# A change to a kernel

A Trainium2 kernel in Tile. Each change is traced through the code before it is run; then its result is given, and at the end why.

## The inputs

The reference program's inputs, by name, type and shape:

~~~text
x: float32 [3125, 128]
src: int32 [100000]
dst: int32 [100000]
edge_type_8: int32 [100000]
L0_gnn_W1: float32 [128, 128]
L0_gnn_b1: float32 [128]
L0_gnn_g1: float32 [128]
L0_gnn_beta1: float32 [128]
L0_gnn_W2: float32 [128, 128]
L0_gnn_b2: float32 [128]
L0_gnn_g2: float32 [128]
L0_gnn_beta2: float32 [128]
L0_gnn_W3: float32 [128, 128]
L0_gnn_b3: float32 [128]
L0_gnn_g3: float32 [128]
L0_gnn_beta3: float32 [128]
L1_gnn_W: float32 [128, 128]
L1_gnn_b: float32 [128]
L2_gnn_eps: float32 [1]
L2_gnn_W1: float32 [128, 128]
L2_gnn_b1: float32 [128]
L2_gnn_g1: float32 [128]
L2_gnn_beta1: float32 [128]
L2_gnn_W2: float32 [128, 128]
L2_gnn_b2: float32 [128]
L2_gnn_g2: float32 [128]
L2_gnn_beta2: float32 [128]
L3_gnn_W1: float32 [8, 128, 256]
L3_gnn_root1: float32 [128, 256]
L3_gnn_b1: float32 [256]
L3_gnn_W2: float32 [8, 256, 128]
L3_gnn_root2: float32 [256, 128]
L3_gnn_b2: float32 [128]
~~~

## The kernel

This version passes the check below. Parts that the changes do not touch are left out, as marked.

~~~python
from contextlib import ExitStack
import concourse.bass as bass
import concourse.tile as tile
from concourse import mybir
from concourse.masks import make_identity
from concourse._compat import with_exitstack
F32 = mybir.dt.float32
BF = mybir.dt.bfloat16
I32 = mybir.dt.int32
F32R = mybir.dt.float32r
U8 = mybir.dt.uint8
U16 = mybir.dt.uint16
# ... lines 13 to 16 left out
DRAM = bass.MemoryType.DRAM
WAIT = mybir.DependencyInfo(mybir.DependencyClass.Sync, mybir.DependencyReason.DATA)
P = 128
D = 128
N = 3125
NB = 25
NP = NB * P
R = 8
RM = 6
# ... lines 26 to 35 left out
SPAN = ((0, 13), (13, 25))
HMAX = 13
def cols(m0, nb):
    return slice(m0 * P, (m0 + nb) * P)
def bcast(ap, n):
    return bass.AP(tensor=ap.tensor, offset=ap.offset, ap=[[0, P], [1, n]])
CH = ((0, 4), (4, 3), (7, 4), (11, 3), (14, 4), (18, 3), (21, 4))
SB = 13
NC2 = 2 * SB
SL = 64
HL = 49 * 64
ND = 14
NG = NB - ND
GT = [34] * (NG - 1) + [15]
GM = 34
GW = 24
PU = 16
def first(t):
    return min(max(4 * t - 8, 0), P - GW)
@with_exitstack
def listed(ctx: ExitStack, tc: tile.TileContext, p: dict, out: bass.AP, bad):
    nc = tc.nc
    const = ctx.enter_context(tc.tile_pool(name="f_const", bufs=1))
    small = ctx.enter_context(tc.tile_pool(name="f_small", bufs=2))
    dram = ctx.enter_context(tc.tile_pool(name="f_dram", bufs=1, space=DRAM))
    ident = const.tile([P, P], F32, name="ident")
    make_identity(nc, ident)
    identb = const.tile([P, P], BF, name="identb")
    nc.vector.tensor_copy(identb, ident)
    onesb = const.tile([P, 1], BF, name="onesb")
    nc.vector.memset(onesb, 1.0)
    ones = const.tile([P, P], F32, name="ones")
    nc.vector.memset(ones, 1.0)
    eps_ln = const.tile([P, 1], F32, name="eps_ln")
    nc.vector.memset(eps_ln, EPS)
    def column(name, n=1):
        t = const.tile([P, n], F32, name=f"c_{name}")
        with nc.allow_non_contiguous_dma(reason="a bias"):
            nc.scalar.dma_start(t, p[name].rearrange("(n p) -> p n", p=P))
        return t
    pk = dram.tile([E + GM * P, 1], I32, name="pk")
# ... lines 77 to 83 stand in the diff
    ht_d = dram.tile([R * NP, 3 * D], BF, name="ht_d")
    xa = const.tile([P, NB, D], F32, name="xa")
    iota2 = const.tile([P, R * NB, 2], BF, name="iota2")
    nc.gpsimd.iota(iota2, pattern=[[1, R * NB], [0, 2]], base=1, channel_multiplier=0,
                   allow_small_or_imprecise_dtypes=True)
    gkey = const.tile([P, NG, GM], BF, name="gkey")
    gsrc = [const.tile([P, NG, GM], I32, name=f"gsrc{i}") for i in range(2)]
    def normalise(y, v, nb, shared=False):
        st = small.tile([P, 4, 6], F32, name="st")
        mv = small.tile([P, 4, 2], F32, name="mv")
        for i in range(nb):
            nc.vector.bn_stats(st[:, i, :], v[:, i, :])
            nc.vector.bn_aggr(mv[:, i, :], st[:, i, :])
        rs = small.tile([P, 4], F32, name="rs")
        nc.scalar.activation(rs[:, :nb], mv[:, :nb, 1], AF.Sqrt, bias=eps_ln, scale=1.0)
        nc.vector.reciprocal(rs[:, :nb], rs[:, :nb])
        if shared:
            ng = small.tile([P, 4], F32, name="ng")
            nc.vector.scalar_tensor_tensor(ng[:, :nb], mv[:, :nb, 0], -1.0, rs[:, :nb],
                                           op0=OP.mult, op1=OP.mult)
        for i in range(nb):
            if shared and i % 2 == 0:
                nc.scalar.activation(y[:, i, :], v[:, i, :], AF.Identity, bias=ng[:, i : i + 1],
                                     scale=rs[:, i : i + 1])
                continue
            nc.vector.tensor_scalar(
                y[:, i, :], v[:, i, :], mv[:, i, 0:1], rs[:, i : i + 1],
                op0=OP.subtract, op1=OP.mult,
            )
    def over_rows(row, n):
# ... lines 114 to 116 left out
    with tc.tile_pool(name="f_bg", bufs=1) as bg, tc.tile_pool(
        name="f_ps", bufs=1, space=PSUM
    ) as psum:
        up = bg.tile([P, 1], F32, name="up")
        nc.vector.memset(up[:SL], 1.0)
        nc.vector.memset(up[SL:], 256.0)
        kT = bg.tile([P, SB, 3, P], BF, name="kT")
        kq = bg.tile([P, SB, P], BF, name="kq")
        begin = bg.tile([P, SB, 2], F32, name="begin")
        def one_hot(o, key, b, u, width, of=None):
            j0 = (b % 2) * 64 + u * PU
            k = kT[:, b // 2, key, j0 : j0 + PU].rearrange("p (j i) -> p j i", i=2)
# ... lines 129 to 132 left out
        with tc.tile_pool(name="f_t1", bufs=1) as t1:
            ei = [t1.tile([EP, ET], I32, name=f"e_{n}") for n in ("dst", "src", "edge_type_8")]
            for t, name in zip(ei, ("dst", "src", "edge_type_8")):
# ... lines 136 to 140 left out
            nc.gpsimd.iota(nid, pattern=[[2 * P, SB], [1, 2]], base=0, channel_multiplier=2,
# ... lines 142 to 158 left out
            nc.scalar.copy(smb, t[:, :500])
# ... lines 160 to 169 left out
            def search(s):
# ... lines 171 to 174 left out
                own = slice(2 * s, 2 * s + 2)
# ... lines 176 to 189 left out
            def keys(s):
                own = slice(2 * s, 2 * s + 2)
# ... lines 192 to 207 left out
                for k, src in ((kb[:, 0, :], f[0]), (kb[:, 1, :], f[1]), (kq[:, s, :], qf)):
                    nc.vector.scalar_tensor_tensor(
                        k.rearrange("p (h t) -> p h t", h=2), src, 1.0, v, op0=OP.add, op1=OP.mult
                    )
                t = psum.tile([P, 1024], BF, name="mi", tag="mi", bufs=2)
                for i, k in enumerate((kb[:, 0, :], kb[:, 1, :], kq[:, s, :])):
                    nc.tensor.transpose(t[:, cols(i, 1)], k, identb)
                nc.scalar.copy(kT[:, s], t[:, : 3 * P].rearrange("p (k c) -> p k c", k=3))
            row = [psum.tile([P, 512], F32, name="acc", tag="acc", bufs=2) for _ in range(2)]
            indp = t1.tile([P, NB, 4], F32, name="indp")
            def total(b):
                at = t1.tile([P, NB, P], BF, name="at", bufs=2)
                for u in range(64 // PU):
# ... lines 221 to 228 left out
                    nc.scalar.copy(
# ... lines 230 to 235 left out
                for i, (m0, nb) in enumerate(((0, 7), (7, 6), (13, 6), (19, 6))):
# ... lines 237 to 250 left out
            for s in range(SB):
                if s + 2 < SB:
                    search(s + 2)
                if s + 1 < SB:
# ... lines 255 to 259 left out
            for g in range(2):
# ... lines 261 to 263 left out
                for i in range(4 * g, min(7, 4 * g + 4)):
                    q, w = 32 * (i % 4), min(512, NP - 512 * i)
                    nc.scalar.copy(rs[q : q + 1, :w], row[g][q : q + 1, :w])
                for c in range(4):
                    nc.tensor.transpose(t[:, cols(c, 1)], rs[:, cols(c, 1)], ident)
# ... lines 269 to 278 left out
            at0 = t1.tile([P, 2, SB], F32, name="at0")
            for i in range(2):
                nc.vector.tensor_scalar(at0[:, i], fine.rearrange("p (s h) -> p s h", h=2)[:, :, 0],
                                        ident[:, 64 * i : 64 * i + 1], None, op0=OP.mult)
            t = psum.tile([P, 512], F32, name="mi", tag="mi", bufs=2)
            nc.tensor.matmul(t[:, :NC2], ones, at0.rearrange("p i s -> p (i s)"), start=True, stop=True)
            nc.scalar.copy(begin, t[:, :NC2].rearrange("p (i s) -> p s i", i=2))
# ... lines 286 to 290 left out
        def relations():
            cnt = bg.tile([P, NC2, R + 1], F32, name="cnt")
            nc.vector.memset(cnt[:, :, R], 0.0)
            for r in range(R):
                ge = bg.tile([P, SB * P], BF, name="ge")
# ... lines 296 to 298 left out
            inv = bg.tile([P, SB, 2, R], F32, name="inv")
            c4 = cnt.rearrange("p (s h) r -> p s h r", h=2)
            nc.vector.tensor_sub(inv, c4[:, :, :, :R], c4[:, :, :, 1:])
            nc.vector.tensor_scalar(inv, inv, 1.0, None, op0=OP.max)
            nc.vector.reciprocal(inv, inv)
            it = bg.tile([R * SB, P, 2], F32, name="it")
            for h in range(2):
                t = psum.tile([P, 512], F32, name="mi", tag="mi", bufs=2)
                iv = bg.tile([P, R, SB], F32, name="iv", bufs=1)
                nc.vector.tensor_copy(iv, inv[:, :, h].rearrange("p s r -> p r s"))
                nc.tensor.transpose(t[: R * SB, :P], iv.rearrange("p r s -> p (r s)"), ident)
                nc.scalar.copy(it[:, :, h], t[: R * SB, :P])
            nc.gpsimd.dma_start(inv_d[:], it.rearrange("p c h -> p (c h)"))
            nc.gpsimd.dma_start(inv_n.rearrange("(s p h) r -> p s (h r)", p=P, h=2),
                                inv.rearrange("p s h r -> p s (h r)"))
            yield
            lines = bg.tile([P, 1], F32, name="lines")
            nc.gpsimd.iota(lines, pattern=[[0, 1]], base=0, channel_multiplier=P,
                           allow_small_or_imprecise_dtypes=True)
            gi = bg.tile([P, SB, 2], I32, name="gi")
            nc.vector.tensor_scalar(gi, begin, lines, None, op0=OP.add)
            ge, gd = [bg.tile([GM, NG, P], I32, name=n, tag="rb", bufs=2) for n in ("gedge", "gdst")]
            for g in range(NG):
                b = ND + g
# ... lines 323 to 333 left out
            gd = bg.tile([P, NG, GM], F32, name="gd")
            gt = bg.tile([P, NG, GM], I32, name="gt")
            for o, a in ((gd, gf[0]), (gt, gf[1])):
                t = psum.tile([P, 512], F32, name="mi", tag="mi", bufs=2)
                for g in range(NG):
                    nc.tensor.transpose(t[:, g * GM : (g + 1) * GM], a[:, g, :], ident[:GM, :GM])
                nc.scalar.copy(o, t[:, : NG * GM].rearrange("p (g t) -> p g t", t=GM))
                yield
            gy = bg.tile([P, NG, GM], I32, name="gy")
# ... lines 343 to 346 left out
            gw = bg.tile([P, NG, GM], F32, name="gw")
            gb = bg.tile([P, NG, GM], F32, name="gb")
            nc.gpsimd.iota(gw, pattern=[[0, NG], [4, GM]], base=-8, channel_multiplier=0,
                           allow_small_or_imprecise_dtypes=True)
            nc.gpsimd.iota(gb, pattern=[[P, NG], [0, GM]], base=ND * P, channel_multiplier=0,
                           allow_small_or_imprecise_dtypes=True)
            nc.vector.tensor_scalar(gw, gw, 0.0, float(P - GW), op0=OP.max, op1=OP.min)
            nc.vector.tensor_add(gw, gw, gb)
            nc.vector.tensor_sub(gd, gd, gw)
            nc.vector.tensor_scalar(gw, gd, 0.0, None, op0=OP.is_ge)
            nc.vector.scalar_tensor_tensor(gw, gd, float(GW), gw, op0=OP.is_lt, op1=OP.mult)
            nc.vector.scalar_tensor_tensor(gd, gd, float(R), gy, op0=OP.mult, op1=OP.add)
            nc.vector.scalar_tensor_tensor(gkey, gd, 1.0, gw, op0=OP.add, op1=OP.mult)
            nc.vector.memset(gw[:, NG - 1, GT[-1] :], 0.0)
            gs = bg.tile([P, 1], F32, name="gs")
            nc.vector.tensor_reduce(gs, gw, axis=AX.XY, op=OP.add)
            t = psum.tile([P, 512], F32, name="mi", tag="mi", bufs=2)
            nc.tensor.matmul(t[:, :1], ones, gs, start=True, stop=True)
            nc.vector.tensor_add(gs, t[:, :1], begin[:, ND // 2, ND % 2 : ND % 2 + 1])
            bad2 = bg.tile([P, 1], I32, name="bad2")
            nc.vector.tensor_scalar(bad2, gs, float(E), None, op0=OP.not_equal)
            nc.vector.tensor_tensor(bad, bad, bad2, op=OP.max)
            yield
            def hots(b, u):
                lo = bg.tile([P, PU // 2, P, 2], BF, name="rlo", bufs=2)
                one_hot(lo, 0, b, u, P)
                flat = lo.rearrange("p a c i -> p (a c i)")
                nc.vector.tensor_scalar(flat, flat, up, None, op0=OP.mult)
                hq = bg.tile([P, PU // 2, R * NB, 2], BF, name="rhq", bufs=2)
                one_hot(hq, 2, b, u, R * NB)
                return lo, hq
            units = [(b, u) for b in range(ND) for u in range(64 // PU)]
            nxt = hots(*units[0])
            rb = None
            n = 0
            for i, (b, u) in enumerate(units):
                lo, hq = nxt
# ... lines 384 to 390 stand in the diff
                        j = v * 4 + k
# ... lines 392 to 398 stand in the diff
                        nc.scalar.copy(o, src)
                    else:
                        nc.vector.tensor_copy(o, src)
                    if v == 1:
                        yield
# ... lines 404 to 411 stand in the diff
        with tc.tile_pool(name="f_nd", bufs=1) as nd:
            nc.vector.memset(xa[:, NB - 1, :], 0.0)
            nc.scalar.dma_start(
                xa[:, : NB - 1, :], p["x"][: (NB - 1) * P].rearrange("(b p) d -> p b d", p=P)
            )
            nc.scalar.dma_start(xa[: N - (NB - 1) * P, NB - 1, :], p["x"][(NB - 1) * P :])
            def square(name):
                t = nd.tile([D, D], F32, name=f"w_{name}")
                nc.scalar.dma_start(t, p[name])
                return t
            def row(name):
                t = nd.tile([P, D], F32, name=f"r_{name}")
                nc.scalar.dma_start(t, bcast(p[name], D))
                return t
            w0 = [square(f"L0_gnn_W{i}") for i in (1, 2, 3)]
            r0 = [[row(f"L0_gnn_{n}{i}") for n in ("b", "g", "beta")] for i in (1, 2, 3)]
            wl = square("L1_gnn_W")
            bl = row("L1_gnn_b")
            def split(pieces, m0, nb, v):
                a, b, c = [t[:, m0 : m0 + nb, :] for t in pieces]
                nc.scalar.copy(a, v)
                e = nd.tile([P, 4, D], F32, name="e", bufs=2)[:, :nb, :]
                nc.vector.tensor_sub(e, v, a)
                nc.scalar.copy(b, e)
                nc.vector.tensor_sub(c, e, b)
            def parts():
                t = nd.tile([P, 3, NB, D], BF, name="parts", bufs=2)
                return [t[:, i] for i in range(3)]
            def load_a(k0, m0, nb):
                m = nd.tile([P, 5 * 512], BF, name="m", bufs=6)
# ... lines 442 to 453 left out
            def fill(rate):
                ahead[0] += rate
                while ahead[0] >= 1.0:
                    next(work, None)
                    ahead[0] -= 1.0
            def product(pieces, load, done, rate, more=None):
                for m0, nb in CH:
                    acc = psum.tile([P, 512], F32, name="acc", tag="acc", bufs=2)
                    o = acc[:, : nb * P]
                    for k0 in range(0, NB, 5):
                        m = load(k0, m0, nb)
                        for k in range(k0, k0 + 5):
                            for i, x in enumerate(pieces):
# ... lines 467 to 469 left out
                        fill(rate)
# ... lines 471 to 473 left out
            def evicted(acc, nb):
                pt = nd.tile([P, 512], F32, name="pt", bufs=2)
                nc.scalar.copy(pt[:, : nb * P], acc[:, : nb * P])
# ... lines 477 to 483 left out
            for m0, nb in CH:
# ... lines 485 to 488 left out
            for layer in range(3):
                nxt = parts()
                def done(m0, nb, acc, layer=layer, nxt=nxt):
# ... lines 492 to 503 left out
                    xs = xa[:, m0 : m0 + nb, :]
# ... lines 505 to 510 left out
                    else:
                        nc.vector.scalar_tensor_tensor(vs, vs, 0.0, xs, op0=OP.max, op1=OP.add)
                        normalise(xs, v, nb)
                        split(nxt, m0, nb, xs)
# ... lines 515 to 518 left out
            nc.tensor.transpose(t[:, :P], wl, ident)
            nc.scalar.copy(wt, t[:, :P])
            nxt = parts()
            def done1(m0, nb, acc, nxt=nxt):
# ... lines 523 to 529 left out
                xs = xa[:, m0 : m0 + nb, :]
                nc.vector.tensor_add(v[:, :nb, :], v[:, :nb, :], xs)
                normalise(xs, v, nb)
                split(nxt, m0, nb, xs)
# ... lines 534 to 537 left out
            nc.scalar.dma_start(eps_c, bcast(p["L2_gnn_eps"], 1))
            nc.vector.tensor_scalar(eps_i, ident, eps_c, None, op0=OP.mult)
# ... lines 540 to 542 left out
            def linear(y, i, src, m0, nb):
                o = psum.tile([P, 512], F32, name="mi", tag="mi", bufs=2)
                nc.tensor.matmul(o[:, : nb * P], w2[i], src, start=True, stop=True)
# ... lines 546 to 552 left out
            def batchnorm_relu(y, i):
                _, g, beta = c2[i]
                ends = [(a, min(a + 512, N)) for a in range(0, N, 512)]
                st = small.tile([P, len(ends), 6], F32, name="bst")
                for j, (a, b) in enumerate(ends):
                    nc.vector.bn_stats(st[:, j, :], y[:, a:b])
                mv = small.tile([P, 2], F32, name="bmv")
                nc.vector.bn_aggr(mv, st)
                s = small.tile([P, 2], F32, name="bsc")
                nc.scalar.activation(s[:, 0:1], mv[:, 1:2], AF.Sqrt, bias=eps_ln, scale=1.0)
                nc.vector.reciprocal(s[:, 0:1], s[:, 0:1])
                nc.vector.tensor_mul(s[:, 0:1], s[:, 0:1], g)
                nc.vector.tensor_mul(s[:, 1:2], mv[:, 0:1], s[:, 0:1])
                nc.vector.tensor_sub(s[:, 1:2], beta, s[:, 1:2])
                for m0, nb in CH:
                    c = cols(m0, nb)
                    nc.scalar.activation(y[:, c], y[:, c], AF.Relu, bias=s[:, 1:2], scale=s[:, 0:1])
            product(cur, load_t, done2, 1.3, own)
            for _ in work:
                pass
            batchnorm_relu(y1, 0)
            y2 = nd.tile([P, NP], F32, name="y2", tag="parts", bufs=2)
            for m0, nb in CH:
                linear(y2, 1, y1[:, cols(m0, nb)], m0, nb)
            batchnorm_relu(y2, 1)
            for m0, nb in CH:
                t = psum.tile([P, 512], F32, name="bld", tag="bld", bufs=2)
                for i in range(nb):
                    o = t[:, cols(i, 1)]
                    nc.tensor.matmul(o, y2[:, cols(m0 + i, 1)], ident, start=True, stop=False)
                    nc.tensor.matmul(o, ident, xa[:, m0 + i, :], start=False, stop=True)
# ... lines 584 to 590 stand in the diff
        root2 = rp.tile([P, 2, D], F32, name="root2")
# ... lines 592 to 602 stand in the diff
        def split2(pieces, m0, nb, x):
            hi, lo = [t[:, m0 : m0 + nb, :] for t in pieces]
            nc.scalar.copy(hi, x)
            nc.vector.tensor_sub(lo, x, hi.bitcast(F32))
        def store3(rows, x):
            n = x.shape[1]
            t = rp.tile([P, 4, 3, D], BF, name="t3", bufs=2)
            a, b, c = [t[:, :n, i, :] for i in range(3)]
            e = rp.tile([P, 4, D], F32, name="e3", bufs=2)[:, :n, :]
            nc.scalar.copy(a, x)
            nc.vector.tensor_sub(e, x, a)
            nc.scalar.copy(b, e)
# ... lines 615 to 632 stand in the diff
                    nc.vector.tensor_copy(v, src)
# ... lines 634 to 648 stand in the diff
                wn = min(P, HL - b * P)
                iv = rp.tile([P, P * R], F32, name="invn", bufs=1)
                nc.scalar.dma_start(iv[:, : wn * R],
                                    bcast(inv_n.rearrange("n r -> (n r)")[b * P * R :], wn * R))
                acc = psum.tile([P, P * R], F32, name="ga", tag="ga", bufs=2)
                seen = set()
                for t in range(GT[g]):
                    if t % 4 == 0:
                        nt = min(4, GM - t)
                        oh = rp.tile([P, 2, GW * R, 2], BF, name="oh", bufs=3)
                        nc.vector.tensor_tensor(
                            oh[:, : nt // 2],
                            iota2[:, None, : GW * R, :].to_broadcast([P, nt // 2, GW * R, 2]),
                            gkey[:, g, t : t + nt].rearrange("p (j i) -> p j i", i=2)[:, :, None, :]
                            .to_broadcast([P, nt // 2, GW * R, 2]),
                            op=OP.is_equal,
                        )
                    gx = rp.tile([P, 3, D], BF, name="gx", bufs=12)
                    nc.gpsimd.indirect_dma_start(
                        out=gx.rearrange("p i c -> p (i c)"), out_offset=None, in_=table[:],
                        in_offset=bass.IndirectOffsetOnAxis(ap=rows[:, g, t : t + 1], axis=0),
                    )
                    c0 = first(t) * R
                    ends = [c0] + ([512] if c0 < 512 < c0 + GW * R else []) + [c0 + GW * R]
                    for i in range(3):
                        for a, z in zip(ends, ends[1:]):
                            nc.tensor.matmul(
                                acc[:, a:z], gx[:, i, :], oh[:, t % 4 // 2, a - c0 : z - c0, t % 2],
                                start=(a // 512 not in seen), stop=(t == GT[g] - 1 and i == 2),
                                skip_group_check=True,
                            )
                            seen.add(a // 512)
                    yield
                put(b, wn, acc[:, : wn * R], iv[:, : wn * R])
                yield
        with tc.tile_pool(name="f_z", bufs=1) as zp:
            w1 = zp.tile([P, R, O1], F32, name="w1")
            nc.scalar.dma_start(w1, p["L3_gnn_W1"].rearrange("r i o -> i r o"))
            wr = zp.tile([P, 2, R, D], F32, name="wr")
            for a in range(2):
                nc.scalar.dma_start(wr[:, a], p["L3_gnn_W2"][:, a * P : (a + 1) * P, :].rearrange("r i o -> i r o"))
            root1 = zp.tile([P, O1], F32, name="root1")
            nc.scalar.dma_start(root1, p["L3_gnn_root1"])
            xs = pair()
            hT = rp.tile([P, 2, NP], F32, name="hT", tag="big", bufs=2)
            nc.vector.memset(hT[:, :, HL:], 0.0)
            for m0, nb in CH:
                split2(xs, m0, nb, x3[:, m0 : m0 + nb, :])
# ... lines 697 to 709 stand in the diff
                    for r in range(R):
# ... lines 711 to 719 stand in the diff
                            nc.tensor.matmul(o, hT[:, a, cols(b, 1)],
                                             wr[:, a, r : r + 4, :].rearrange("p r c -> p (r c)"),
                                             start=(a == 0), stop=(a == 1))
                        store3(ht_d.rearrange("(r n) c -> n r c", r=R)[b * P : (b + 1) * P, r : r + 4],
                               blocks(o))
            zg = [None]
            def put1(b, wn, acc, inv):
                m0, nb = [c for c in CH if c[0] <= b < c[0] + c[1]][0]
                if b == m0:
                    zg[0] = zp.tile([P, R, 512], F32, name="z", bufs=2)
                o = zg[0][:, :, (b - m0) * P : (b - m0) * P + wn].rearrange("p r n -> p n r")
# ... lines 731 to 746 stand in the diff
            def fetch(r):
                pieces = pair()
                for m0 in range(0, NB, 5):
                    t = hp.tile([P, 5, 3, D], BF, name="back", bufs=2)
                    r0 = r * NP + m0 * P
                    nc.sync.dma_start(t.rearrange("p b i c -> p b (i c)"),
                                      ht_d[r0 : r0 + 5 * P].rearrange("(b p) c -> p b c", p=P))
                    f = hp.tile([P, 5, D], F32, name="f", bufs=2)
                    nc.vector.tensor_add(f, t[:, :, 0], t[:, :, 1])
                    nc.vector.tensor_add(f, f, t[:, :, 2])
                    split2(pieces, m0, 5, f)
                return pieces
            oT = hp.tile([P, NP], F32, name="oT")
            for m0, nb in CH:
                o = psum.tile([P, 512], F32, name="mi", tag="mi", bufs=2)
                for a in range(2):
                    nc.tensor.matmul(o[:, : nb * P], root2[:, a, :], hT[:, a, cols(m0, nb)],
                                     start=(a == 0), stop=(a == 1))
                nc.scalar.activation(oT[:, cols(m0, nb)], o[:, : nb * P], AF.Identity, bias=b2)
            def finish(m0, nb):
                t = psum.tile([P, 512], F32, name="mi", tag="mi", bufs=2)
                for i in range(nb):
                    nc.tensor.transpose(t[:, cols(i, 1)], oT[:, cols(m0 + i, 1)], ident)
                y = hp.tile([P, 4, D], F32, name="y", bufs=2)
                nc.vector.tensor_add(y[:, :nb, :], blocks(t[:, : nb * P]), x3[:, m0 : m0 + nb, :])
                normalise(y, y, nb)
                full = min(m0 + nb, NB - 1)
                nc.scalar.dma_start(out[m0 * P : full * P].rearrange("(b p) d -> p b d", p=P), y[:, : full - m0, :])
                if full < m0 + nb:
                    nc.scalar.dma_start(out[full * P :], y[: N - full * P, full - m0, :])
            def put2(b, wn, acc, inv):
                s = hp.tile([P, P * R], F32, name="sg", bufs=1)
                nc.vector.tensor_mul(s[:, : wn * R], acc, inv)
                e = hp.tile([P, P], F32, name="eg", bufs=1)
                nc.vector.tensor_reduce(e[:, :wn], s[:, : wn * R].rearrange("p (n r) -> p n r", r=R),
                                        axis=AX.X, op=OP.add)
                c = slice(b * P, b * P + wn)
                nc.vector.tensor_add(oT[:, c], oT[:, c], e[:, :wn])
                for m0, nb in CH:
                    if b == m0 + nb - 1:
                        finish(m0, nb)
            work = gathered(ht_d, gsrc[1], put2)
            ahead[0] = -14
# ... lines 790 to 803 stand in the diff
                        finish(m0, nb)
                hr = nxt
            for _ in work:
                pass
@with_exitstack
def general(ctx: ExitStack, tc: tile.TileContext, p: dict, out: bass.AP):
    nc = tc.nc
    const = ctx.enter_context(tc.tile_pool(name="const", bufs=1))
    small = ctx.enter_context(tc.tile_pool(name="small", bufs=3))
    dram = ctx.enter_context(tc.tile_pool(name="dram", bufs=1, space=DRAM))
    ident = const.tile([P, P], F32, name="ident")
    make_identity(nc, ident)
    eps_ln = const.tile([P, 1], F32, name="eps_ln")
    nc.vector.memset(eps_ln, EPS)
    def column(name, n=1):
        t = const.tile([P, n], F32, name=f"c_{name}")
        with nc.allow_non_contiguous_dma(reason="a bias"):
            nc.scalar.dma_start(t, p[name].rearrange("(n p) -> p n", p=P))
        return t
    TAIL = 8 * EP
    few = dram.tile([NQ * NP * NP + TAIL, 1], F32, name="few")
    rel = dram.tile([RM * NP * NP + TAIL, 1], F32, name="rel")
    adj = dram.tile([NP, NP], F32, name="adj")
    adj_t = dram.tile([NP, NP], F32, name="adj_t")
    inv_d = dram.tile([R * NB, P], F32, name="inv_d")
    few_v = few[: NQ * NP * NP].rearrange("(b p c) o -> b p (c o)", p=P, c=NP)
    rel_v = rel[: RM * NP * NP].rearrange("(b p c) o -> b p (c o)", p=P, c=NP)
    adj_v = adj.rearrange("(b p) c -> p b c", p=P)
    adjt_v = adj_t.rearrange("(b p) c -> p b c", p=P)
    xa = const.tile([P, NB, D], F32, name="xa")
# ... lines 834 to 854 left out
    def aggregate(lhs, load, psum, done, each=None, step=None):
        for h in range(2):
            accs = [psum.tile([P, 512], F32, name="acc", tag="acc", bufs=5) for _ in HALVES[h]]
            c0 = SPAN[h][0]
            for k in range(NB):
                m = load(k, h)
                for acc, (m0, nb) in zip(accs, HALVES[h]):
                    own = each is not None and m0 <= k < m0 + nb
                    mms = [(acc[:, : nb * P], m[:, cols(m0 - c0, nb)], k == 0, k == NB - 1)]
# ... lines 864 to 871 left out
    def loader(pool, view, last):
        def load(k, h):
            b0, b1 = SPAN[h]
            m = pool.tile([P, HMAX * P], F32, name="m", tag="m", bufs=6)
            ld = nc.sync.dma_start(m[:, : (b1 - b0) * P], view(k)[:, b0 * P : b1 * P])
# ... lines 877 to 880 left out
    def transposed(psum, src, m0, nb):
        t = psum.tile([P, 512], F32, name="mi", tag="mi", bufs=2)
        for i in range(nb):
            nc.tensor.transpose(t[:, cols(i, 1)], src(m0 + i), ident)
        return t
    with tc.tile_pool(name="edges", bufs=1) as ed, tc.tile_pool(
        name="rows", bufs=2
    ) as wk, tc.tile_pool(name="ps", bufs=1, space=PSUM) as psum:
# ... lines 889 to 896 left out
        for t, base in ((few, NQ * NP * NP), (rel, RM * NP * NP)):
# ... lines 898 to 907 left out
        with tc.tile_pool(name="pre", bufs=1) as pre:
# ... lines 909 to 911 left out
            for t, name in ((si, "src"), (di, "dst"), (ei, "edge_type_8")):
# ... lines 913 to 915 left out
            nc.scalar.dma_start(diag, ident[:, None, :].to_broadcast([P, NB, P]))
            lows, highs = [], []
            for n, (lo, hi, t) in enumerate(((s_lo, s_hi, si), (d_lo, d_hi, di))):
# ... lines 919 to 939 left out
        before = ed.tile([EP, (2 * FG - 1) * EP], F32, name="before")
        nc.gpsimd.iota(before, pattern=[[1, (2 * FG - 1) * EP]], base=-(FG - 1) * EP,
                       channel_multiplier=-1, allow_small_or_imprecise_dtypes=True)
        nc.vector.tensor_scalar(before, before, 0.0, DUP - 1.0, op0=OP.is_lt, op1=OP.mult)
        nc.vector.tensor_scalar(before, before, 1.0, None, op0=OP.add)
# ... lines 945 to 947 left out
        def count(table, base, idx, key, skip, g_n, sb, lo, hi, n_hi, hist, last):
            keyf = key.bitcast(F32)
            w = g_n * EP
            keys = dram.tile([ET, EP], F32, name=f"keys{base}")
            for c in range(ET // 100):
                pt = psum.tile([P, 512], F32, name="mi", tag="mi", bufs=2)
                nc.tensor.transpose(pt[:100, :EP], keyf[:, c * 100 : (c + 1) * 100], ident[:EP, :EP])
# ... lines 955 to 959 left out
            for s in range(ET // sb):
                own = slice(s * sb, (s + 1) * sb)
                rows = wk.tile([P, 20 * EP], F32, name="rows", tag="rows", bufs=2)
                nc.sync.dma_start(rows[:, : sb * EP], bcast(keys[s * sb :], sb * EP))
# ... lines 964 to 1009 left out
        for s, _ in enumerate(fews):
            cl = clear(rel[s * piece : (s + 1) * piece])
            tc.add_manual_dep(cl.ins, last_a[0].ins.name, WAIT, reason="spread over the groups")
        with tc.tile_pool(name="nodes", bufs=1) as nd:
# ... lines 1014 to 1027 left out
            def row(name):
                t = nd.tile([P, D], F32, name=f"r_{name}")
                nc.scalar.dma_start(t, bcast(p[name], D))
# ... lines 1031 to 1034 left out
            rels = count(rel, RM * NP * NP, idx_r, key_r, far, 5, 20, d_lo, d_hi, R * NB, cnt, last_r)
            ahead = [0.0]
            def fill(k, h, m, rate=0.5):
                ahead[0] += rate
# ... lines 1039 to 1044 left out
            def fold(lhs, done):
                for h in range(2):
                    for m0, nb in HALVES[h]:
                        acc = psum.tile([P, 512], F32, name="acc", tag="acc", bufs=5)
                        for k in range(m0, m0 + nb):
                            for dh in range(2):
                                b0, b1 = SPAN[dh]
                                w = (b1 - b0) * P
# ... lines 1053 to 1058 left out
                                nc.scalar.dma_start(adjt_v[:, k, b0 * P : b1 * P], m[:, :w])
                                at = nd.tile([P, HMAX, P], F32, name="at", tag="at", bufs=2)
                                for c0, cn in HALVES[dh]:
                                    t = transposed(psum, lambda b: m[:, cols(b - b0, 1)], c0, cn)
                                    nc.scalar.copy(at[:, c0 - b0 : c0 - b0 + cn, :],
                                                   t[:, : cn * P].rearrange("p (b c) -> p b c", c=P))
                                nc.scalar.dma_start(adj_v[:, b0:b1, cols(k, 1)], at[:, : b1 - b0, :])
                                for b in range(b0, b1):
                                    nc.tensor.matmul(acc[:, cols(k - m0, 1)], lhs(b), at[:, b - b0, :],
# ... lines 1068 to 1071 left out
            for layer in range(3):
                v = nd.tile([P, NB, D], F32, name="v", tag="v", bufs=1)
                un = nd.tile([P, NB, D], F32, name="un", tag="u", bufs=2) if layer < 2 else None
                def done(h, m0, nb, acc, layer=layer, v=v, un=un):
                    pt = nd.tile([P, 512], F32, name="pt", tag="pt", bufs=3)
                    nc.scalar.copy(pt[:, : nb * P], acc[:, : nb * P])
# ... lines 1078 to 1089 left out
                    b0, b1 = SPAN[h]
                    n = b1 - b0
                    normalise(v, v, b0, b1)
                    vs = v[:, b0:b1, :]
                    nc.vector.tensor_mul(vs, vs, over_rows(g, n))
                    nc.vector.tensor_add(vs, vs, over_rows(beta, n))
                    if un is not None:
                        nc.vector.scalar_tensor_tensor(
                            un[:, b0:b1, :], vs, 0.0, dinv[:, b0:b1, None].to_broadcast([P, n, D]),
                            op0=OP.max, op1=OP.mult,
                        )
                    else:
                        nc.vector.scalar_tensor_tensor(vs, vs, 0.0, x0[:, b0:b1, :],
                                                       op0=OP.max, op1=OP.add)
                        normalise(x1, v, b0, b1)
# ... lines 1105 to 1113 left out
            nc.scalar.copy(wt, t[:, :P])
            hl1 = nd.tile([P, NB, D], F32, name="hl1", tag="u", bufs=2)
            for m0, nb in HALVES[0] + HALVES[1]:
                t = transposed(psum, lambda b: x1[:, b, :], m0, nb)
                xt = nd.tile([P, 512], F32, name="xt", tag="pt", bufs=3)
                nc.scalar.copy(xt[:, : nb * P], t[:, : nb * P])
# ... lines 1120 to 1129 left out
            def done1(h, m0, nb, acc):
                pt = nd.tile([P, 512], F32, name="pt", tag="pt", bufs=3)
                nc.scalar.copy(pt[:, : nb * P], acc[:, : nb * P])
# ... lines 1133 to 1142 left out
            nc.scalar.dma_start(eps_c, bcast(p["L2_gnn_eps"], 1))
            nc.vector.tensor_scalar(eps_i, ident, eps_c, None, op0=OP.mult)
# ... lines 1145 to 1147 left out
            def linear(y, i, src, m0, nb):
                o = psum.tile([P, 512], F32, name="mi", tag="mi", bufs=2)
                nc.tensor.matmul(o[:, : nb * P], w2[i], src, start=True, stop=True)
                nc.scalar.activation(y[:, cols(m0, nb)], o[:, : nb * P], AF.Identity, bias=c2[i][0])
            def done2(h, m0, nb, acc):
                pt = nd.tile([P, 512], F32, name="pt", tag="pt", bufs=3)
                nc.scalar.copy(pt[:, : nb * P], acc[:, : nb * P])
                linear(y1, 0, pt[:, : nb * P], m0, nb)
            def batchnorm_relu(y, i):
# ... lines 1157 to 1159 left out
                for j, (a, b) in enumerate(parts):
# ... lines 1161 to 1169 left out
                for m0, nb in HALVES[0] + HALVES[1]:
                    c = cols(m0, nb)
                    nc.scalar.activation(y[:, c], y[:, c], AF.Relu, bias=s[:, 1:2], scale=s[:, 0:1])
# ... lines 1173 to 1177 left out
            for c in range(2):
                t = psum.tile([P, 512], F32, name="mi", tag="mi", bufs=2)
                nc.tensor.transpose(t[:100, :P], inv_c[:, c * 100 : (c + 1) * 100], ident)
                it = wk.tile([100, P], F32, name="it", tag="it")
                nc.scalar.copy(it, t[:100, :P])
                nc.sync.dma_start(inv_d[c * 100 : (c + 1) * 100], it)
# ... lines 1184 to 1197 left out
    x3 = xa
    with tc.tile_pool(name="rel", bufs=1) as rp, tc.tile_pool(
        name="psr", bufs=1, space=PSUM
    ) as psum:
        w1 = rp.tile([P, R, O1], F32, name="w1")
        nc.scalar.dma_start(w1, p["L3_gnn_W1"].rearrange("r i o -> i r o"))
        root1 = rp.tile([P, O1], F32, name="root1")
        nc.scalar.dma_start(root1, p["L3_gnn_root1"])
        b1 = column("L3_gnn_b1", 2)
        wr = rp.tile([P, 2, R, D], F32, name="wr")
        for a in range(2):
            nc.scalar.dma_start(wr[:, a], p["L3_gnn_W2"][:, a * P : (a + 1) * P, :].rearrange("r i o -> i r o"))
        root2 = rp.tile([P, 2, D], F32, name="root2")
        nc.scalar.dma_start(root2, p["L3_gnn_root2"].rearrange("(a i) o -> i a o", i=P))
        b2 = column("L3_gnn_b2")
        def load_inv(r, h):
            b0, b1_ = SPAN[h]
            t = rp.tile([P, HMAX * P], F32, name="inv", tag="inv", bufs=2)
            nc.scalar.dma_start(t[:, : (b1_ - b0) * P], bcast(inv_d[r * NB + b0 :], (b1_ - b0) * P))
            return t
        hT = rp.tile([P, 2, NP], F32, name="hT")
        x3t = rp.tile([P, NP], F32, name="x3t")
        for m0, nb in HALVES[0] + HALVES[1]:
            t = psum.tile([P, 512], F32, name="mi", tag="mi", bufs=2)
            for i in range(nb):
                nc.tensor.transpose(t[:, cols(i, 1)], x3[:, m0 + i, :], ident)
            nc.scalar.copy(x3t[:, cols(m0, nb)], t[:, : nb * P])
        loads = [loader(rp, lambda k, r=r: rel_v[r * NB + k], last_r) for r in range(RM)]
        loads += [loader(rp, lambda k, q=q: few_v[q * NB + k], last_a) for q in range(1, NQ)]
        def products(h, r, lhs, inv, put):
            b0 = SPAN[h][0]
            accs = [psum.tile([P, 512], F32, name="acc", tag="acc", bufs=6) for _ in HALVES[h]]
            for k in range(NB):
                m = loads[r](k, h)
                for acc, (m0, nb) in zip(accs, HALVES[h]):
                    nc.tensor.matmul(acc[:, : nb * P], lhs(k), m[:, cols(m0 - b0, nb)],
                                     start=(k == 0), stop=(k == NB - 1))
            for acc, (m0, nb) in zip(accs, HALVES[h]):
                put(m0, nb, acc, inv[:, cols(m0 - b0, nb)])
        with tc.tile_pool(name="z", bufs=1) as zp:
            for h in range(2):
                b0 = SPAN[h][0]
                z = zp.tile([P, R, HMAX * P], F32, name="z")
                for r in range(R):
                    def put(m0, nb, acc, inv, r=r):
                        nc.vector.tensor_mul(z[:, r, cols(m0 - b0, nb)], acc[:, : nb * P], inv)
                    products(h, r, lambda k: x3[:, k, :], load_inv(r, h), put)
                for m0, nb in HALVES[h]:
                    for a in range(2):
                        o = psum.tile([P, 512], F32, name="mi", tag="mi", bufs=2)
                        c = slice(a * P, (a + 1) * P)
                        nc.tensor.matmul(o[:, : nb * P], root1[:, c], x3t[:, cols(m0, nb)],
                                         start=True, stop=False)
                        for r in range(R):
                            nc.tensor.matmul(o[:, : nb * P], w1[:, r, c], z[:, r, cols(m0 - b0, nb)],
                                             start=False, stop=(r == R - 1))
                        nc.scalar.activation(hT[:, a, cols(m0, nb)], o[:, : nb * P], AF.Relu,
                                             bias=b1[:, a : a + 1])
        with tc.tile_pool(name="hr", bufs=1) as hp:
            def project(r):
                hr = hp.tile([P, NB, D], F32, name="hr", bufs=2)
                for m0, nb in HALVES[0] + HALVES[1]:
                    o = psum.tile([P, 512], F32, name="mi", tag="mi", bufs=2)
                    for i in range(nb):
                        for a in range(2):
                            nc.tensor.matmul(o[:, cols(i, 1)], hT[:, a, cols(m0 + i, 1)], wr[:, a, r, :],
                                             start=(a == 0), stop=(a == 1))
                    nc.scalar.copy(hr[:, m0 : m0 + nb, :],
                                   o[:, : nb * P].rearrange("p (b c) -> p b c", c=D))
                return hr
            oT = hp.tile([P, NP], F32, name="oT")
            for m0, nb in HALVES[0] + HALVES[1]:
                o = psum.tile([P, 512], F32, name="mi", tag="mi", bufs=2)
                for a in range(2):
                    nc.tensor.matmul(o[:, : nb * P], root2[:, a, :], hT[:, a, cols(m0, nb)],
                                     start=(a == 0), stop=(a == 1))
                nc.scalar.activation(oT[:, cols(m0, nb)], o[:, : nb * P], AF.Identity, bias=b2)
            def gather(m0, nb, acc, inv):
                s = hp.tile([P, 512], F32, name="s", bufs=3)
                nc.vector.tensor_mul(s[:, : nb * P], acc[:, : nb * P], inv)
                c = cols(m0, nb)
                nc.vector.tensor_add(oT[:, c], oT[:, c], s[:, : nb * P])
            hr = project(0)
            for r in range(R):
                nxt = None
                for h in range(2):
                    products(h, r, lambda k, hr=hr: hr[:, k, :], load_inv(r, h), gather)
                    if h == 0 and r + 1 < R:
                        nxt = project(r + 1)
                hr = nxt
            y = hp.tile([P, NB, D], F32, name="y")
            for h in range(2):
                for m0, nb in HALVES[h]:
                    t = psum.tile([P, 512], F32, name="mi", tag="mi", bufs=2)
                    for i in range(nb):
                        nc.tensor.transpose(t[:, cols(i, 1)], oT[:, cols(m0 + i, 1)], ident)
                    nc.vector.tensor_add(
                        y[:, m0 : m0 + nb, :], t[:, : nb * P].rearrange("p (b c) -> p b c", c=D),
                        x3[:, m0 : m0 + nb, :],
                    )
                b0, b1_ = SPAN[h]
                normalise(y, y, b0, b1_)
                full = min(b1_, NB - 1)
                nc.sync.dma_start(out[b0 * P : full * P].rearrange("(b p) d -> p b d", p=P), y[:, b0:full, :])
# ... lines 1302 to 1309 left out
_INS = (
    ["x", "src", "dst", "edge_type_8"]
# ... lines 1312 to 1335 left out
~~~

## The check

Each version is built for the chip and then run in the instruction-level simulator with its race detector on. The run must end, and the outputs must be finite and agree with the reference within bounds. A version can fail by a data race, a semaphore race, a deadlock, NaN or inf, wrong values, a read of memory that it has not written, or a refusal by the build. The simulator fills memory that was never written with NaN and refuses most reads of bytes that still belong to an earlier tile. Tile gives a tile its slot at its first write; tiles of one tag take their slots in the order in which the code first writes them, while other ready work may be reordered; a deadlock over slots is found when the kernel is built. The race detector takes semaphore waits and drains, with what follows from them, as order. Queue order serves between TensorE's matmuls and transposes, except in the row-tile case below; on another engine it does not order a compute instruction's write after an earlier compute instruction's read, whatever the distance. It also counts as data races, when nothing orders them, two engines on one PSUM bank and 32-partition quadrant, reads included; two matmuls from different row tiles of one tiling mode into one bank and quadrant; and two Pool instructions in which different Q7 cores both read or both write the same 16 partitions, the cores being counted from each operand's start partition. A wait on an engine's compute instruction covers its earlier compute instructions. Most reads of SBUF or PSUM bytes last written under another tensor's name are refused, padding included.

## Change 1, to the kernel above

~~~diff
--- before.py
+++ after.py
@@ -77,7 +77,7 @@
     dsf = dram.tile([E // 200, 200], F32, name="dsf")
     adj = dram.tile([NB, P, NP], BF, name="adj")
     adj_t = dram.tile([NB, P, NB, P], BF, name="adj_t")
-    rel = [dram.tile([ND, P, NB, P], U8, name=f"rel{r}") for r in range(R)]
+    rel = [dram.tile([2 * ND, P, NB, 64], U8, name=f"rel{r}") for r in range(R)]
     inv_d = dram.tile([R * SB, 2 * P], F32, name="inv_d")
     inv_n = dram.tile([SB * 2 * P, R], F32, name="inv_n")
     xt_d = dram.tile([NP, 3 * D], BF, name="xt_d")
@@ -384,7 +384,7 @@
                 if i + 1 < len(units):
                     nxt = hots(*units[i + 1])
                 if u == 0:
-                    rb = bg.tile([P, R * NB, 64], U16, name="rb", bufs=2)
+                    rb = bg.tile([P, 2, R * NB, 32], U16, name="rb", bufs=2)
                 for v in range(PU // 4):
                     pt = psum.tile([P, 4, 256], F32, name="bld", tag="bld", bufs=2)
                     for k in range(4):
@@ -392,7 +392,7 @@
                         nc.tensor.matmul(pt[:, k, : R * NB], lo[:, j // 2, :, j % 2], hq[:, j // 2, :, j % 2],
                                          start=True, stop=True)
                     j0 = u * PU + v * 4
-                    o = rb[:, :, j0 : j0 + 4]
+                    o = rb[:, j0 // 32, :, j0 % 32 : j0 % 32 + 4]
                     src = pt[:, :, : R * NB].rearrange("p j q -> p q j")
                     n += 1
                     if n % 5 < 4:
@@ -404,8 +404,8 @@
                 if u == 64 // PU - 1:
                     for r in range(R):
                         nc.gpsimd.dma_start(
-                            rel[r][b].rearrange("p s d -> p (s d)").bitcast(U16),
-                            rb[:, r * NB : (r + 1) * NB, :].rearrange("p s j -> p (s j)"),
+                            rel[r][2 * b : 2 * b + 2].rearrange("h p s d -> p h (s d)").bitcast(U16),
+                            rb[:, :, r * NB : (r + 1) * NB, :].rearrange("p h s j -> p h (s j)"),
                         )
                 yield
         work = relations()
@@ -584,7 +584,8 @@
                 normalise(xa[:, m0 : m0 + nb, :], blocks(t), nb, True)
     O1 = 256
     x3 = xa
-    DENSE = [c for c in CH if c[0] < ND]
+    CW = 7 * 64
+    DENSE = [(7 * i, 7 * i // 2, (7 * i + 7) // 2 - 7 * i // 2) for i in range(2 * ND // 7)]
     with tc.tile_pool(name="f_rel", bufs=1) as rp, tc.tile_pool(
         name="f_psr", bufs=1, space=PSUM
     ) as psum:
@@ -592,11 +593,11 @@
         nc.scalar.dma_start(root2, p["L3_gnn_root2"].rearrange("(a i) o -> i a o", i=P))
         b1 = column("L3_gnn_b1", 2)
         b2 = column("L3_gnn_b2")
-        def load_inv(r, m0, nb):
-            t = rp.tile([P, 512], F32, name="inv", bufs=2)
-            v = inv_d.rearrange("r c -> (r c)")[r * SB * 2 * P + m0 * P :]
-            nc.scalar.dma_start(t[:, : nb * P], bcast(v, nb * P))
-            return t[:, : nb * P]
+        def load_inv(r, h0):
+            t = rp.tile([P, CW], F32, name="inv", bufs=2)
+            v = inv_d.rearrange("r c -> (r c)")[r * SB * 2 * P + h0 * 64 :]
+            nc.scalar.dma_start(t, bcast(v, CW))
+            return t
         def pair():
             t = rp.tile([P, 2, NB, D], F32R, name="hilo", tag="big", bufs=2)
             return [t[:, 0], t[:, 1]]
@@ -615,18 +616,15 @@
             nc.vector.tensor_sub(c, e, b)
             nc.sync.dma_start(rows, t[:, :n].rearrange("p b i c -> p b (i c)"))
         ahead = [0.0]
-        def relation(r, m0, nb, pieces, work, rate):
+        def relation(r, h0, pieces, work, rate):
             acc = psum.tile([P, 512], F32, name="acc", tag="acc", bufs=2)
-            w = nb * P
+            m8 = rp.tile([P, 7, NB, 64], U8, name="m8", bufs=2)
+            nc.sync.dma_start(m8.rearrange("p h k d -> p h (k d)"),
+                              rel[r][h0 : h0 + 7].rearrange("h p k d -> p h (k d)"))
             for g in range(5):
-                m8 = rp.tile([P, 4, 5, P], U8, name="m8", bufs=6)
-                nc.sync.dma_start(
-                    m8[:, :nb].rearrange("p b k d -> p b (k d)"),
-                    rel[r][m0 : m0 + nb, :, 5 * g : 5 * g + 5].rearrange("b p k d -> p b (k d)"),
-                )
-                m = rp.tile([P, 5, 4 * P + 8], F32R, name="m", bufs=3)
-                v = m[:, :, :w].rearrange("p k (b d) -> p k b d", d=P)
-                src = m8[:, :nb].rearrange("p b k d -> p k b d")
+                m = rp.tile([P, 5, CW + 8], F32R, name="m", bufs=3)
+                v = m[:, :, :CW].rearrange("p k (h d) -> p k h d", d=64)
+                src = m8[:, :, 5 * g : 5 * g + 5].rearrange("p h k d -> p k h d")
                 if g % 2:
                     nc.scalar.copy(v, src)
                 else:
@@ -634,15 +632,14 @@
                 for k in range(5):
                     for i, x in enumerate(pieces):
                         nc.tensor.matmul(
-                            acc[:, :w], x[:, 5 * g + k, :],
-                            m[:, k, :w],
+                            acc[:, :CW], x[:, 5 * g + k, :], m[:, k, :CW],
                             start=(g == 0 and k == 0 and i == 0), stop=(g == 4 and k == 4 and i == 1),
                         )
                 ahead[0] += rate
                 while ahead[0] >= 1.0:
                     next(work, None)
                     ahead[0] -= 1.0
-            return acc[:, :w]
+            return acc[:, :CW]
         def gathered(table, rows, put):
             for g in range(NG):
                 b = ND + g
@@ -697,13 +694,13 @@
             for m0, nb in CH:
                 store3(xt_d[m0 * P : (m0 + nb) * P].rearrange("(b p) c -> p b c", p=P),
                        x3[:, m0 : m0 + nb, :])
-            def linear1(z, m0, nb):
-                w = min(nb * P, HL - m0 * P)
+            def linear1(z, c0, w, whole):
+                b0 = c0 // P
                 x3t = zp.tile([P, 512], F32, name="x3t", bufs=1)
                 t = psum.tile([P, 512], F32, name="mi", tag="mi", bufs=2)
-                for i in range(nb):
-                    nc.tensor.transpose(t[:, cols(i, 1)], x3[:, m0 + i, :], ident)
-                nc.scalar.copy(x3t[:, : nb * P], t[:, : nb * P])
+                for b in range(b0, -(-(c0 + w) // P)):
+                    nc.tensor.transpose(t[:, cols(b - b0, 1)], x3[:, b, :], ident)
+                nc.scalar.copy(x3t[:, :w], t[:, c0 - b0 * P : c0 - b0 * P + w])
                 for a in range(2):
                     o = psum.tile([P, 512], F32, name="mi", tag="mi", bufs=2)
                     c = slice(a * P, (a + 1) * P)
@@ -711,9 +708,9 @@
                         nc.tensor.matmul(o[:, :w], w1[:, r, c], z[:, r, :w],
                                          start=(r == 0), stop=False)
                     nc.tensor.matmul(o[:, :w], root1[:, c], x3t[:, :w], start=False, stop=True)
-                    nc.scalar.activation(hT[:, a, m0 * P : m0 * P + w], o[:, :w], AF.Relu,
+                    nc.scalar.activation(hT[:, a, c0 : c0 + w], o[:, :w], AF.Relu,
                                          bias=b1[:, a : a + 1])
-                for b in range(m0, m0 + nb):
+                for b in whole:
                     for r in range(0, R, 4):
                         o = psum.tile([P, 512], F32, name="mi", tag="mi", bufs=2)
                         for a in range(2):
@@ -731,16 +728,16 @@
                 nc.vector.tensor_mul(o, acc.rearrange("p (n r) -> p n r", r=R),
                                      inv.rearrange("p (n r) -> p n r", r=R))
                 if b == m0 + nb - 1:
-                    linear1(zg[0], m0, nb)
+                    linear1(zg[0], m0 * P, min(nb * P, HL - m0 * P), range(m0, m0 + nb))
             work = gathered(xt_d, gsrc[0], put1)
             ahead[0] = -14
-            for m0, nb in DENSE:
+            for h0, m0, nb in DENSE:
                 z = zp.tile([P, R, 512], F32, name="z", bufs=2)
                 for r in range(R):
-                    inv = load_inv(r, m0, nb)
-                    acc = relation(r, m0, nb, xs, work, 2.2)
-                    nc.vector.tensor_mul(z[:, r, : nb * P], acc, inv)
-                linear1(z, m0, nb)
+                    inv = load_inv(r, h0)
+                    acc = relation(r, h0, xs, work, 2.2)
+                    nc.vector.tensor_mul(z[:, r, :CW], acc, inv)
+                linear1(z, h0 * 64, CW, range(m0, m0 + nb))
             for _ in work:
                 pass
         with tc.tile_pool(name="f_hr", bufs=1) as hp:
@@ -790,14 +787,13 @@
             hr = fetch(0)
             for r in range(R):
                 nxt = None
-                for i, (m0, nb) in enumerate(DENSE):
-                    inv = load_inv(r, m0, nb)
-                    acc = relation(r, m0, nb, hr, work, 2.2)
-                    s = hp.tile([P, 512], F32, name="s", bufs=2)
-                    w = nb * P
-                    nc.vector.tensor_mul(s[:, :w], acc, inv)
-                    c = cols(m0, nb)
-                    nc.vector.tensor_add(oT[:, c], oT[:, c], s[:, :w])
+                for i, (h0, m0, nb) in enumerate(DENSE):
+                    inv = load_inv(r, h0)
+                    acc = relation(r, h0, hr, work, 2.2)
+                    s = hp.tile([P, CW], F32, name="s", bufs=2)
+                    nc.vector.tensor_mul(s, acc, inv)
+                    c = slice(h0 * 64, h0 * 64 + CW)
+                    nc.vector.tensor_add(oT[:, c], oT[:, c], s)
                     if i == 0 and r + 1 < R:
                         nxt = fetch(r + 1)
                     if r == R - 1:
~~~

### Trace

1. Hunks in order.
- `rel`: from `[ND, P, NB, P]` to `[2 * ND, P, NB, 64]` U8, 8 DRAM tiles.
- `rb`: `[P, R*NB, 64]` to `[P, 2, R*NB, 32]` U16, two slots.
- `o`: the slice of `rb` that receives four j columns.
- Pool-queue store of `rb` into `rel`.
- `CW = 448`; `DENSE` becomes triples.
- `load_inv`: tag `inv`, 448 columns.
- `relation`: one `m8` of `[P,7,NB,64]`, bufs 2, replaces five loads with bufs 6; `m` is `[P,5,456]`; matmuls are 448 wide.
- `linear1`: arguments `c0, w, whole`; transposes, copy and `hT` columns change.
- `put1`, the first-layer loop and the second-layer loop: new calls.

2. Store side. u runs 0..3 and v 0..3, so `j0 = u * PU + v * 4` is 0, 4, ..., 60. `rb[:, j0 // 32, :, j0 % 32 : j0 % 32 + 4]` gives half 0, columns 0:4 first; j0=28 gives half 0, 28:32; j0=32 gives half 1, 0:4; j0=60 gives half 1, 28:32. No group of four crosses a half. Sixteen writes cover all 2 x 200 x 32 elements. `src` is `[P,200,4]` and so is `o`. The output is in SBUF, so the PSUM rule on narrow writes does not touch it.

3. Byte order. Each U16 holds two counts, weighted by `up` = 1 and 256, so j stands for destinations 2j and 2j+1 of block b. Half 0 is destinations 0..63 and half 1 is 64..127. That matches half index 2b+h in `rel`.

4. Store shapes. The destination `rel[r][2 * b : 2 * b + 2]` is `[2,128,25,64]`, viewed as `[128,2,1600]` U8, then `[128,2,800]` U16. Does the bitcast survive the permutation? The last dim is a contiguous 1600-byte run. The outer steps are 1600 and 204800 bytes, both even. The source `rb[:, :, r*NB:(r+1)*NB, :]` becomes `[128,2,(25 x 32)=800]`, contiguous within each half. Partition stays in dim 0 and later dims stay inside the row. For b=13 the slice is 26:28, the end of the tile. The printed lines leave no mismatch; only the builder's bitcast itself is unprinted.

5. `DENSE` by hand, range(4): i=0 gives (0,0,3); i=1 gives (7,3,4), since 7//2=3 and 14//2=7; i=2 gives (14,7,3), since 21//2=10; i=3 gives (21,10,4). Column ranges are 0:448, 448:896, 896:1344, 1344:1792. Blocks 0-2, 3-6, 7-9, 10-13 add up to ND=14. Each `whole` range ends at or before the columns completed: 384<=448, 896, 1280<=1344, 1792.

6. `load_inv`. Each relation owns SB*256=3328 contiguous values of `inv_d`, stored as `p h` pairs in destination order. The offset `h0 * 64` is 0, 448, 896, 1344; the last read ends at 1792. The whole `[P,448]` tile is written and then read in full.

7. `relation` load. `rel[r][h0 : h0 + 7]` becomes `[128,7,1600]`; the destination is the same shape and fully written. h0=7 reads halves 7..13, so it includes one half of block 3, whose store also wrote half 6. Which line orders store before load? `for _ in work: pass` exhausts `relations()` before `f_rel` opens, and the DRAM tile's accesses carry the dependence. The stores are Pool DMAs and the loads are SP DMAs, so queue order would prove nothing; the tracked completion wait is what orders them.

8. Widening copy. `src` for g is `m8[:, :, 5g:5g+5]`, seen as `[P,5,7,64]` with steps 64, 1600, 1. `v` is `[P,5,7,64]` over `m[:, :, :448]` with row step 456. Three free dims each are encodable in a 4-D pattern. Destination column h*64+d matches destination (h0+h)*64+d. k indexes source block 5g+k and meets `x[:, 5 * g + k, :]`. g=0 starts at block 0; g=4 ends at block 24. The eight padding columns are never read by the matmul, which takes `m[:, k, :CW]`. Output width 448 fp32 is 1792 bytes, within one bank, and start/stop still bracket 50 matmuls.

9. `m8` slots. One tile per call, bufs 2; its last reader is the g=4 copy. Call n+2 waits for call n's copies, and those depend only on earlier loads and on `m` slots freed by matmuls. Generator code run in between uses `gx`, `oh`, `invn`, `ga`, `mi`, not `m8`. There is no circular hold. The `acc` tag pattern is as before: one open tile per call.

10. `z` slots. A dense z and a gathered `zg[0]` may be live together, which is two of two. A new dense z is first written only after the previous `linear1` in code; likewise for gathered ones. The step count is still 4 x 8 x 5 = 160, so pacing is unaltered.

11. `linear1` transposes. c0=0: b 0..3, copy t[0:448]. c0=448: b0=3, end ceil(896/128)=7, b 3..6, copy t[64:512]. c0=896: b 7..10, copy t[0:448]. c0=1344: b0=10, end 14, copy t[64:512]. For gathered c0=1792, w=512: b 14..17. c0=2304, w=384: 18..20. c0=2688, w=min(512,448)=448: 21..24. Every copied column was just transposed, at most four blocks in 512 columns. The ceiling expression parses as negated floor of a negated sum, which is right.

12. `hT` reads. Block 3 (384:512) is projected after chunk 1; columns 384:448 came from chunk 0, 448:512 from chunk 1. Block 10 is likewise split at 1344. Could block 24 read unwritten bytes? `nc.vector.memset(hT[:, :, HL:], 0.0)` covers 3136:3200. `ht_d` therefore receives all 25 blocks.

13. Second layer. `c` is `h0 * 64 : h0 * 64 + CW`; oT is updated over 0:1792. At r=7, `finish(0,3)` reads 0:384 after chunk 0, and `finish(3,4)` reads 384:896 after chunk 1. `finish(7,3)` and `finish(10,4)` follow the same rule. `put2` finishes only at b=17, 20, 24, so no block is written twice or missed. Its oT columns begin at 1792.

14. Space at the `f_z` stage, per partition. f_rel: 1024 + 3584 + 51200 + 6144 + 4096 + 22400 (m8) + 27360 (m) + 4096 + 4608 + 9216 = 133728. f_z: 8192+8192+1024+2048+32768 = 52224. Printed constants are about 18700 and small tiles under 1000. The sum is near 205600 against about 208 KiB, about 7 KiB clear. Growth over the passing version is 7040-3840-512 = 2688 bytes. Unprinted constants are not countable, but would have to exceed 7 KiB. PSUM stays 2+2+4 banks.

15. Weighing. No step leaves a fault. The riskiest new accesses are the half-block `hT` read, closed by `range(m0, m0 + nb)` with m0*P+nb*P never beyond the written columns, and the permuted bitcast store, closed by the contiguous 1600-byte last dim. The residual risk is a build refusal over space or that bitcast. The forecast is a pass.

Verdict before the run: it passes the check (chance of passing: 88 in 100).

### Result

The version passed the check. It also gave the right result on a Trainium2 chip.

## Why change 1 passed

A near version produced NaN or inf:

~~~text
NonfiniteError: ht_d_95 has 49152 nan elements, 20%
~~~

From that version to this one:

~~~diff
--- before.py
+++ after.py
@@ -586,5 +586,5 @@
     x3 = xa
     CW = 7 * 64
-    DENSE = [(7 * i, (7 * i + 1) // 2, (7 * i + 7) // 2 - (7 * i + 1) // 2) for i in range(2 * ND // 7)]
+    DENSE = [(7 * i, 7 * i // 2, (7 * i + 7) // 2 - 7 * i // 2) for i in range(2 * ND // 7)]
     with tc.tile_pool(name="f_rel", bufs=1) as rp, tc.tile_pool(
         name="f_psr", bufs=1, space=PSUM
~~~

A chunk is now 448 columns, three and a half blocks, so each block split between chunks must be projected exactly once, after both halves of `hT` exist. `7 * i // 2` as start and `(7 * i + 7) // 2` as end give blocks 0-2, 3-6, 7-9, 10-13: each start equals the previous end. Each end stays inside the finished columns: 384 of 448, 896, 1280 of 1344, 1792. So `for b in whole:` stores every dense block, and blocks 3 and 10 wait for the chunk that completes them.

The near version started at `(7 * i + 1) // 2`, giving starts 0, 4, 7, 11 with the same ends 3, 7, 10, 14. Blocks 3 and 10 were in no range, so their `ht_d` rows were never stored. The message fits: `fetch` reads five blocks at once, 5 x 128 x 384 = 245760 elements, and one missing block is 128 x 384 = 49152, exactly 20%. The message does not name the reader; the load at m0=0 or m0=10 in `fetch` is likely. The deciding rule, that every row read must first be written, comes from the code together with the stated check, which fills unwritten memory with NaN. The same triples drive `finish`, so the near version would also have left those output blocks unwritten (not run that far).

The trace in hindsight. The forecast was right. Steps 5 and 12 decided it: the four block ranges were run by hand and add up to 14, and blocks 3 and 10 are projected only after their second halves. Step 13 applied the same ranges to `finish`. The byte sums of step 14 recount to 133728 and 52224, and the growth to 2688. Step 3 rests in part on left-out lines for the pairing of column j with destinations 2j and 2j+1, and step 14 on constants not printed. The pass settles both of its open doubts for this version, the space and the bitcast of the permuted `rel` view.

To carry over. When a chunk no longer covers a whole number of blocks, list every chunk's block range: each must start where the last ended, and none may end past the columns already finished.
